# A change to a kernel

A Trainium2 kernel in raw Bass. Each change is traced through the code before it is run; then its result is given, and at the end why.

## The inputs

From the reference program:

~~~python
kernel_name = 'mk_xattn_ffn_d4_seqx_r8_530e8c'
~~~

The reference program's inputs, by name, type and shape:

~~~text
x: float32 [4, 256, 256]
itok_BxS_13_99985: int32 [4, 256]
ctx_2048: float32 [4, 256, 256]
L0_ffn_w1: float32 [682, 256]
L0_ffn_w3: float32 [682, 256]
L0_ffn_w2: float32 [256, 682]
L1_xattn_w: float32 [256]
L1_xattn_u: float32 [256]
L1_ffn_gate_weight: float32 [64, 256]
L1_ffn_inv_mapping: int32 [8, 8]
L1_ffn_mask_up_W: float32 [8, 256, 8]
L1_ffn_gate_W: float32 [8, 176, 256]
L1_ffn_gate_qa: float32 [8, 8, 8, 256]
L1_ffn_gate_qb: float32 [8, 8, 176, 8]
L1_ffn_gate_scale: float32 [8, 176]
L1_ffn_up_W: float32 [8, 176, 256]
L1_ffn_up_qa: float32 [8, 8, 8, 256]
L1_ffn_up_qb: float32 [8, 8, 176, 8]
L1_ffn_up_scale: float32 [8, 176]
L1_ffn_down_W: float32 [8, 256, 176]
L1_ffn_down_qa: float32 [8, 8, 8, 176]
L1_ffn_down_qb: float32 [8, 8, 256, 8]
L1_ffn_down_scale: float32 [8, 256]
L1_ffn_sh_gate_W: float32 [352, 256]
L1_ffn_sh_up_W: float32 [352, 256]
L1_ffn_sh_down_W: float32 [256, 352]
L2_xattn_Wq: float32 [256, 256]
L2_xattn_bq: float32 [256]
L2_xattn_Wkv: float32 [256, 512]
L2_xattn_bkv: float32 [512]
L2_xattn_Wp: float32 [256, 256]
L2_xattn_bp: float32 [256]
L2_ffn_w1: float32 [704, 256]
L2_ffn_w2: float32 [704, 256]
L2_ffn_w3: float32 [256, 704]
L3_xattn_Wq: float32 [256, 256]
L3_xattn_Wg: float32 [256, 256]
L3_xattn_bg: float32 [256]
L3_xattn_Wkv: float32 [512, 256]
L3_xattn_Wo: float32 [256, 256]
L3_ffn_gate_w: float32 [1024, 256]
L3_ffn_up_w: float32 [1024, 256]
L3_ffn_down_w: float32 [256, 1024]
~~~

## The kernel

This version passes the check below. Parts that the changes do not touch are left out, as marked.

~~~python
from contextlib import ExitStack
import math
import concourse.bass as bass
from concourse import mybir
ALU = mybir.AluOpType
ACT = mybir.ActivationFunctionType
AX = mybir.AxisListType
F32 = mybir.dt.float32
BF16 = mybir.dt.bfloat16
I32 = mybir.dt.int32
I16 = mybir.dt.int16
F16 = mybir.dt.float16
F32R = mybir.dt.float32r
P = 128
D = 256
KC = D // P
BATCH = 4
SEQ = 256
TOK = BATCH * SEQ
TT = TOK // P
HALF = 512
TH = TOK // HALF
TOKENS_PER_EXPERT = 12500 // 4
NF = 8
NK = 8
NR = 8
NE = NF * NK
# ... lines 28 to 31 left out
GATES = NE + NF
# ... lines 33 to 44 left out
def build(nc, a, out, stop=None):
# ... lines 46 to 49 left out
    with ExitStack() as ctx:
        def sb(name, shape, dt=F32):
            return ctx.enter_context(nc.sbuf_tensor(name, shape, dt))
        def sem(name):
            return ctx.enter_context(nc.semaphore(name))
        ps = ctx.enter_context(nc.psum_tensor("ps", [P, 8, 512], F32))
        x_t = sb("x_t", [P, KC, TOK])
        xn_t = sb("xn_t", [P, KC, TOK])
        xc = sb("xc", [P, TH, KC, HALF])
        sq = sb("sq", [P, KC, HALF])
# ... lines 60 to 63 left out
        act_buf = sb("act_buf", [P, 2, HALF])
        hid_buf = sb("hid_buf", [P, 2, HALF])
# ... lines 66 to 71 left out
        with nc.sbuf_tensor("arena", [P, ARENA * 256], F32) as arena:
            pass
        split_names = []
        def over_arena(words, at):
            name = f"arena_split{len(split_names)}"
            split_names.append(name)
            with ExitStack() as place:
                if at:
                    place.enter_context(nc.sbuf_tensor(name + "_before", [P, at], F32))
                return place.enter_context(nc.sbuf_tensor(name, [P, words], F32R))
        class Cut:
            def __init__(self, kb):
                self.at = int(kb * 256)
            def __call__(self, shape, dt=F32, parts=P):
                n = 1
                for s in shape:
                    n *= s
                words = n if dt in (F32, I32, F32R) else (n + 1) // 2
                if dt == F32R:
                    self.at = -(-self.at // 8) * 8
                    words = -(-words // 8) * 8
                    v = over_arena(words, self.at)[0:parts, 0:n]
                else:
                    v = arena[0:parts, self.at:self.at + words]
                self.at += words
                assert self.at <= ARENA * 256, self.at / 256
                if dt not in (F32, F32R):
                    v = v.bitcast(dt)
                if len(shape) > 1:
                    names = "abcd"[:len(shape)]
                    v = v.rearrange(f"p ({' '.join(names)}) -> p {' '.join(names)}",
                                    **{c: s for c, s in zip(names[1:], shape[1:])})
                return v
# ... lines 105 to 107 left out
        tid = c([TOK], I32)
# ... lines 109 to 116 left out
        c = Cut(0)
        xn_parts = {"l0": [c([KC, TOK], F32R) for _ in range(2)]}
        hid_parts = {"l0": c([3, 2, HALF], F32R)}
        assert c.at / 256 <= 34
        c = Cut(ARENA - 24 - 18)
# ... lines 122 to 126 left out
        c = Cut(75.5)
        w_l1 = [c([3, D]), c([3, D]), c([KC, H1])]
        wt_l1 = [c([KC, H1]), c([KC, H1]), c([3, D])]
        gw_nat = c([D])
# ... lines 131 to 147 stand in the diff
        assert c.at / 256 <= late_at
        c = Cut(45.0625)
        slots = []
        for _ in range(2):
            slots.append(dict(
# ... lines 153 to 161 left out
        tern_tmp2 = Cut(45.0625)([6 * D])
        c = Cut(0)
        wk = dict(w=c([KC]), u=c([KC]), **{n: c([KC, 2, SEQ + 1]) for n in ("o", "p", "q")},
# ... lines 165 to 175 stand in the diff
        moe.update(xe_parts=c([TH, 2, KC, HALF], F32R))
        part_weights(slots[0])
        assert c.at / 256 <= 45.25
        c = Cut(0)
# ... lines 180 to 182 left out
        q_s = c([HEADS, TOK], BF16)
        k_s = c([HEADS, TOK], BF16)
# ... lines 185 to 187 left out
        v_t = xc[:, :, :, :].rearrange("p h k t -> p (h k t)").rearrange("p (k t) -> p k t", k=KC)
        vn_t = sq[:, :, :].rearrange("p k t -> p (k t)").bitcast(BF16).rearrange("p (k t) -> p k t", k=KC)
# ... lines 190 to 227 left out
        c = Cut(0)
# ... lines 229 to 231 left out
        xq_t = c([KC, TOK])
        h_tok = c([2, H3])
        h_act = c([H3])
# ... lines 235 to 243 stand in the diff
        x_ready = sem("x_ready")
        ln_mean, ln_xc, ln_sq, ln_var, ln_sd, ln_diag, ln_rows, xn_ready = (sem(n) for n in (
            "ln_mean", "ln_xc", "ln_sq", "ln_var", "ln_sd", "ln_diag", "ln_rows", "xn_ready"))
        hid_ready, act_ready, gated, hid_used, y_ready = (sem(n) for n in (
            "hid_ready", "act_ready", "gated", "hid_used", "y_ready"))
        xn_high, xn_low, hid_high, hid_low = (sem(n) for n in ("xn_high", "xn_low", "hid_high", "hid_low"))
        tern_part, tern_sum = sem("tern_part"), sem("tern_sum")
        mx_step = sem("mx_step")
        exp_in, exp_out = sem("exp_in"), sem("exp_out")
        wk_d, wk_g, wk_decay, wk_in, wk_mix, wk_den, wk_inv = (sem(n) for n in (
# ... lines 254 to 265 stand in the diff
        vn_ready, vn_turned, v_copied = sem("vn_ready"), sem("vn_turned"), sem("v_copied")
        att_s, att_max, att_bias, att_exp, att_v, att_o_used, att_pe_turned, att_pe_copied = (
            sem(n) for n in ("att_s", "att_max", "att_bias", "att_exp", "att_v", "att_o_used", "att_pe_turned",
                             "att_pe_copied"))
        att_t = [sem(f"att_t{i}") for i in range(7)]
        att_rz = sem("att_rz")
        ot_turned, ot_copied, att_done = sem("ot_turned"), sem("ot_copied"), sem("att_done")
        lx_kv, lx_min_r, lx_exp_r, lx_kf, lx_v, lx_sum, lx_bd = (sem(n) for n in (
            "lx_kv", "lx_min_r", "lx_exp_r", "lx_kf", "lx_v", "lx_sum", "lx_bd"))
        lx_qg, lx_qmin_r, lx_act, lx_qf, lx_att, lx_or, lx_x = (sem(n) for n in (
            "lx_qg", "lx_qmin_r", "lx_act", "lx_qf", "lx_att", "lx_or", "lx_x"))
        xt_turned, xt_copied, xq_ready, xq_turned, xq_copied = (sem(n) for n in (
            "xt_turned", "xt_copied", "xq_ready", "xq_turned", "xq_copied"))
        res_copied = sem("res_copied")
        m_gu, m_act, m_mul, m_h, m_ht, m_htc, m_o, m_res = (sem(n) for n in (
            "m_gu", "m_act", "m_mul", "m_h", "m_ht", "m_htc", "m_o", "m_res"))
        stored = [sem("stored_even"), sem("stored_odd")]
# ... lines 283 to 347 left out
        def part_of(name, part):
            g0, g1 = marks[name]
# ... lines 350 to 387 left out
        l0 = std_ffn("l0", wt_l0, H0)
        l1 = std_ffn("l1", wt_l1, H1)
        l2 = std_ffn("l2", wt_l2, H2)
        unit = split_unit = 0
# ... lines 392 to 425 left out
        def tok(h):
            return slice(h * HALF, (h + 1) * HALF)
# ... lines 428 to 445 left out
        def _(sp):
            sp.dma_start(x_nat, a["x"].rearrange("b (c p) d -> p (b c) d", p=P)).then_inc(load["x"], 16)
            sp.dma_start(ctx_nat, a["ctx_2048"].rearrange("b (c p) d -> p (b c) d", p=P)).then_inc(load["ctx"], 16)
            sp.dma_start(tid, a["itok_BxS_13_99985"].rearrange("b s -> (b s)").partition_broadcast(P)
                         ).then_inc(load["tid"], 16)
            def rows_in(dst, src, s):
                full = src.shape[0] // P
                sp.dma_start(dst[:, 0:full, :], src[0:full * P, :].rearrange("(c p) d -> p c d", p=P)).then_inc(s, 16)
                if src.shape[0] % P:
                    sp.dma_start(dst[0:src.shape[0] % P, full, :], src[full * P:, :]).then_inc(s, 16)
            for w, n in zip(w_l0, ("L0_ffn_w1", "L0_ffn_w3", "L0_ffn_w2")):
                rows_in(w, a[n], load["l0"])
            for w, n in zip(w_l1, ("L1_ffn_sh_gate_W", "L1_ffn_sh_up_W", "L1_ffn_sh_down_W")):
                rows_in(w, a[n], load["l1"])
            sp.dma_start(gw_nat[0:NE, :], a["L1_ffn_gate_weight"]).then_inc(load["mu"], 16)
            for k in range(KC):
                sp.dma_start(mu_nat[:, k], a["L1_ffn_mask_up_W"][:, k * P:(k + 1) * P, :].rearrange("f p k -> p f k")
                             ).then_inc(load["mu"], 16)
            sp.dma_start(inv_row[0:NE], a["L1_ffn_inv_mapping"].rearrange("f k -> (f k)").partition_broadcast(NE)
                         ).then_inc(load["inv"], 16)
            for w, n in zip(w_l2, ("L2_ffn_w1", "L2_ffn_w2", "L2_ffn_w3")):
                rows_in(w, a[n], load["l2"])
            for w, n in zip(w_l3, ("L3_ffn_gate_w", "L3_ffn_up_w", "L3_ffn_down_w")):
                rows_in(w, a[n], load["l3"])
# ... lines 470 to 476 stand in the diff
                        ("L1_ffn_gate_W", "L1_ffn_gate_qb", "L1_ffn_gate_qa", "L1_ffn_gate_scale"),
                        ("L1_ffn_up_W", "L1_ffn_up_qb", "L1_ffn_up_qa", "L1_ffn_up_scale"))):
                    r0 = 64 * j
                    go(b["main"][:, j, :], a[w][f1, 0:P].rearrange("f p d -> p (f d)"))
                    go(b["rest"][r0:r0 + REST], a[w][f1, P:INNER].rearrange("f p d -> p (f d)"))
                    go(b["qa"][r0:r0 + 64], a[qa][f1].rearrange("f k r d -> (f k r) d"))
                    go(b["qb"][:, r0:r0 + 64].rearrange("p (k r) -> p k r", k=NK),
                       a[qb][f1, :, 0:P, :].rearrange("f k p r -> p (f k) r"))
                    go(b["qb_rest"][r0:r0 + REST, r0:r0 + 64].rearrange("p (k r) -> p k r", k=NK),
                       a[qb][f1, :, P:INNER, :].rearrange("f k p r -> p (f k) r"))
                    go(b["s_main"][:, j:j + 1], a[sc][f1, 0:P].rearrange("f p -> p f"), True)
                    go(b["s_rest"][r0:r0 + REST], a[sc][f1, P:INNER].rearrange("f p -> p f"), True)
                down = a["L1_ffn_down_W"][f1].rearrange("f (c p) d -> p (f c) d", p=P)
                go(b["d"][:, :, PACK:], down[:, :, 0:P])
                go(b["d"][:, :, 64:PACK], down[:, :, P:INNER])
                dqa = a["L1_ffn_down_qa"][f1].rearrange("f k r d -> (f k r) d")
                go(b["dqa"][0:64, PACK:], dqa[:, 0:P])
                go(b["dqa"][0:64, 64:PACK], dqa[:, P:INNER])
                for i in range(KC):
                    go(b["d"][:, i, 0:64].rearrange("p (k r) -> p k r", k=NK),
                       a["L1_ffn_down_qb"][f1, :, i * P:(i + 1) * P, :].rearrange("f k p r -> p (f k) r"))
                go(b["s_down"], a["L1_ffn_down_scale"][f1].rearrange("f (c p) -> p (f c)", p=P), True)
            sp.wait_ge(x_ready, 2 * LN["wkv"] + 2)
# ... lines 500 to 519 stand in the diff
                             allow_slow_non_contiguous=True).then_inc(load["l2x"], 16)
            sp.dma_start(att_small["bpp"], a["L2_xattn_bp"].rearrange("(k p) -> p k", p=P),
                             allow_slow_non_contiguous=True).then_inc(load["l2x"], 16)
            for u in range(UNITS):
                if by_pe(u):
                    continue
                sp.wait_ge(att_exp, u + 1)
                if u >= 8:
                    sp.wait_ge(att_v, u - 7)
                sp.dma_start_transpose(att_yt[:, u % 8].bitcast(BF16), att_y[:, u % 4, :].bitcast(BF16)
                                       ).then_inc(att_t[u % 8], 16)
            sp.wait_ge(x_ready, 2 * LN["l2"] + 2)
# ... lines 532 to 536 left out
            for t in range(TT):
                sp.wait_ge(m_res, t + 1)
                sp.dma_start(rows[t], res[:, t % 2, :]).then_inc(stored[t % 2], 16)
            for s in stored:
                sp.wait_ge(s, 16 * TT // 2)
        @block.gpsimd
        def _(pool):
            made = 0
            def step(ins):
                nonlocal made
                made += 1
                ins.then_inc(pool_step, 1)
                pool.wait_ge(pool_step, made)
# ... lines 550 to 552 left out
            step(pool.affine_select(out=ident[:, :], in_=ones[:, :], compare_op=ALU.is_equal, fill=0.0, base=0,
                                    pattern=[[-1, P]], channel_multiplier=1))
            step(pool.tensor_copy(ident_b[:, :], ident[:, :]))
            pool.sem_inc(const_ready, 1)
            hm = head_mask[:, :].rearrange("p (a b) -> p a b", a=P // HD)
            on = ones[:, :].rearrange("p (a b) -> p a b", a=P // HD)
            step(pool.affine_select(out=hm, in_=on, compare_op=ALU.is_ge, fill=0.0, base=0,
# ... lines 560 to 585 stand in the diff
                step(pool.memset(b["rest"], 0.0))
                step(pool.memset(b["qb_rest"], 0.0))
                step(pool.memset(b["dqa"], 0.0))
                step(pool.memset(b["s_rest"], 0.0))
            pool.sem_inc(slots_clear, 1)
        @block.tensor
        def _(pe):
            def mm(o, l, r, start, stop):
                return pe.matmul(o, l, r, start=start, stop=stop)
            def ln_mean_of(name, h):
# ... lines 596 to 598 left out
                if name == "l2x":
                    pe.wait_ge(moe_x, 2 * NF + h)
# ... lines 601 to 674 left out
            def ternary(n):
# ... lines 676 to 678 left out
                mm(ps[:, 7, 0:6], ones[:, :], tern_s[n - 1][:, 0:6], True, True).then_inc(tern_sum, 1)
# ... lines 680 to 703 left out
            def turn_first(f, s):
                b = slots[s]
                pe.wait_ge(moe_fixed, f + 1)
# ... lines 707 to 709 left out
                turned(P, 1, 256, b["dqa"][0:64, PACK:]).then_inc(moe_turn_a, 1)
# ... lines 711 to 713 left out
                last.then_inc(moe_turn_d, 1)
            def turn_second(f, s):
# ... lines 716 to 719 left out
                turned(P, 1, 384, b["qb_rest"][0:PACK]).then_inc(moe_turn_a, 1)
# ... lines 721 to 724 left out
                last.then_inc(moe_turn_d, 1)
# ... lines 726 to 732 left out
            def logits():
                pe.wait_ge(xn_ready, 2 * LN["l1"] + 2)
# ... lines 735 to 760 left out
            ffn(l1, norm_and_router)
            turn_first(0, 0)
            pe.wait_ge(rt_gt, 1)
            for t in range(TT):
                last = pe.transpose(ps[0:GATES, 6 + t // 4, (t % 4) * P:(t % 4 + 1) * P], rt["gt"][:, t, :], ident[:, :])
            last.then_inc(rt_gatest, 1)
            pe.wait_ge(moe_ev_act, 1)
            pe.wait_ge(moe_ev_dve, 1)
            turn_second(0, 0)
            pe.wait_ge(moe_ev_act, 2)
            pe.wait_ge(moe_ev_dve, 2)
# ... lines 772 to 795 stand in the diff
                    for i, j in ((0, 0), (0, 1), (1, 0)):
                        last = mm(o, w[:, i, k * m:(k + 1) * m], moe["xe_parts"][:, h, j, k, :],
                                  start and k == 0 and i == j, stop and k == KC - 1 and i == 1)
                return last
            def codes(f, s, h):
                n = f * 2 + h
                if h == 0:
                    pe.wait_ge(moe_ev_act, f * 2 + 1)
                    pe.wait_ge(moe_ev_dve, f * 2 + 1)
                pe.wait_ge(moe_xl, n + 1)
                in_parts(ps[:, 0, :], slots[s]["qaT"], h, True, True).then_inc(moe_a, 1)
            def inner(f, s, h, last_expert):
                n = f * 2 + h
                b, aw = slots[s], moe["aw"]
                if h == 0:
                    pe.wait_ge(moe_ev_act, f * 2 + 2)
                if h == 0:
                    pe.wait_ge(moe_ev_dve, f * 2 + 2)
                elif not last_expert:
                    pe.wait_ge(moe_ev_dve, f * 2 + 3)
# ... lines 816 to 818 left out
                pe.wait_ge(moe_aw, n + 1)
                mm(ps[:, 2, :], b["qbT"][0:64, :], aw[0:64, :], False, True).then_inc(moe_h, 1)
                mm(ps[:, 3, :], b["qbT"][64:128, :], aw[64:128, :], False, True).then_inc(moe_h, 1)
                mm(ps[0:PACK, 4, :], b["qb_restT"], aw, False, True).then_inc(moe_h, 1)
            def down_codes(f, s, h):
                n = f * 2 + h
                pe.wait_ge(moe_hg, n * 2 + 2)
                mm(ps[0:64, 2, :], slots[s]["dqaT"], moe["h"], True, False)
                mm(ps[0:64, 2, :], slots[s]["dqa_restT"][64:PACK, :], moe["pack"][64:PACK, :], False, True
                   ).then_inc(moe_ad, 1)
            def result_first(f, s, h):
                n = f * 2 + h
                pe.wait_ge(moe_x, n + 1)
                for o in range(KC):
                    mm(ps[:, 5 + o, :], slots[s]["dT"][:, o * P:(o + 1) * P], moe["h"], True, False)
            def result_second(f, s, h):
                n = f * 2 + h
                pe.wait_ge(moe_awd, n + 1)
                for o in range(KC):
                    last = mm(ps[:, 5 + o, :], slots[s]["packT"][0:PACK, o * P:(o + 1) * P], moe["pack"][0:PACK, :],
                              False, True)
                last.then_inc(moe_y, 1)
            def unit(f, s, h, final):
                ahead = (f, s, 1) if h == 0 else (f + 1, 1 - s, 0)
                inner(f, s, h, final)
# ... lines 844 to 850 stand in the diff
                if not final:
                    pe.wait_ge(moe_xe, f * 2 + (h + 2))
                    (turn_first, turn_second)[h](f + 1, 1 - s)
                result_first(f, s, h)
                if not final or h == 0:
                    codes(*ahead)
                else:
                    ln_var_of("l2x", 0)
# ... lines 859 to 869 stand in the diff
            pe.wait_ge(load["l2w"], 16 * 4)
            pe.wait_ge(xn_ready, 2 * LN["l2x"] + 1)
            for n in range(2 * TT):
# ... lines 873 to 887 left out
                mm(o, ones[0:1, :], row, False, True).then_inc(pj_ready, 1)
# ... lines 889 to 1030 left out
            def tokens_turned_back(src, h, done=None):
                for k in range(KC):
                    if done is not None:
                        pe.wait_ge(*done(2 * h + k))
# ... lines 1035 to 1097 left out
        def _(act):
            def ln_sq_of(name, h):
# ... lines 1100 to 1103 left out
                act.activation(ln_sq_tile(name, h), xc[:, h], ACT.Square).then_inc(ln_sq, 1)
# ... lines 1105 to 1109 left out
            def ln_high(name, h):
                if name in SPLIT:
                    act.wait_ge(xn_ready, 2 * LN[name] + h + 1)
                    act.activation(xn_parts[name][0][:, :, tok(h)], xn_t[:, :, tok(h)], ACT.Copy).then_inc(xn_high, 1)
# ... lines 1114 to 1203 left out
            ffn(l1, ACT.Silu, None, norm_and_router)
            def copy_first(f, s):
                b = slots[s]
                act.wait_ge(moe_turn_a, f * 2 + 1)
                act.activation(b["qaT"][:, 0, :], ps[:, 1, 0:256], ACT.Copy)
                act.activation(b["dqa_restT"][0:PACK], ps[0:PACK, 1, 320:384], ACT.Copy)
                act.activation(b["dqaT"], ps[:, 1, 256:320], ACT.Copy).then_inc(moe_ev_act, 1)
            def copy_second(f, s):
                b = slots[s]
                act.wait_ge(moe_turn_a, f * 2 + 2)
                act.activation(b["restT"][:, 0, :], ps[:, 1, 0:KC * PACK], ACT.Copy)
                act.activation(b["qbT"], ps[:, 1, 256:384], ACT.Copy)
                act.activation(b["qb_restT"], ps[:, 1, 384:384 + PACK], ACT.Copy).then_inc(moe_ev_act, 1)
            copy_first(0, 0)
# ... lines 1218 to 1232 stand in the diff
            def unit(f, s, h, final):
                n = f * 2 + h
                act.wait_ge(moe_h, n * 3 + 1)
                act.activation(moe["s"][:, 0, :], ps[:, 2, :], ACT.Silu).then_inc(moe_s, 1)
                act.wait_ge(moe_h, n * 3 + 3)
# ... lines 1238 to 1257 stand in the diff
                t = n % TT
                if n == 1:
                    ln_sq_of("l2x", 1)
# ... lines 1261 to 1263 left out
                if n < TT:
                    act.activation(k_tok[:, t, :], ps[:, n % 4, 0:D], ACT.Copy).then_inc(pj_used, 1)
                else:
                    act.activation(q_tok[:, t, :], ps[:, n % 4, 0:D], ACT.Copy, scale=1.0 / math.sqrt(HD)
# ... lines 1268 to 1328 left out
            for n in range(4, 8):
                h, k = divmod(n - 4, 2)
                act.wait_ge(xt_turned, n + 1)
                act.activation(x_tok[:, 4 * h:4 * h + 4, k * P:(k + 1) * P],
                               ps[:, n - 4, :].rearrange("p (t d) -> p t d", t=4), ACT.Copy).then_inc(res_copied, 1)
            for n in range(4):
                h, k = divmod(n, 2)
                act.wait_ge(xq_turned, n + 1)
                act.activation(xq_t[:, k, tok(h)], ps[:, 4 + k, :], ACT.Copy).then_inc(xq_copied, 1)
# ... lines 1338 to 1342 left out
            def hidden_copied(t):
# ... lines 1344 to 1346 left out
                act.activation(hq_t[:, t % 2].rearrange("p a b -> p (a b)").rearrange("p (a b) -> p a b", a=2), ps[:, 4:6, :],
                               ACT.Copy).then_inc(m_htc, 1)
# ... lines 1349 to 1354 left out
        def _(dve):
            made = 0
            def step(ins):
                nonlocal made
                made += 1
                ins.then_inc(dve_step, 1)
                dve.wait_ge(dve_step, made)
            TS, TTN, STT = dve.tensor_scalar, dve.tensor_tensor, dve.scalar_tensor_tensor
# ... lines 1363 to 1369 left out
            def ln_diag_of(name, h):
# ... lines 1371 to 1375 left out
                TTN(rsd_diag[:, :, :], ident[:, :].unsqueeze(1).to_broadcast([P, 4, P]),
                    rsd[:, h, :].unsqueeze(2).to_broadcast([P, 4, P]), ALU.mult).then_inc(ln_diag, 1)
# ... lines 1378 to 1387 left out
            def ln_low(name, h):
                if name in SPLIT:
                    dve.wait_ge(xn_high, 2 * SPLIT[name] + h + 1)
                    high, low = xn_parts[name]
                    TTN(low[:, :, tok(h)], xn_t[:, :, tok(h)], high[:, :, tok(h)], ALU.subtract).then_inc(xn_low, 1)
# ... lines 1393 to 1398 left out
            def ffn(s, gate, y_scale=None, between=None, lead=None):
                at = ln_steps(s["n"])
                for h in range(TH):
# ... lines 1402 to 1404 left out
                    for i in range(s["n"]):
# ... lines 1406 to 1412 left out
                        gate(h, i, r, act_buf[0:r, u % 2, :], ps[0:r, 2 * (u % 2), :], ps[0:r, 2 * (u % 2) + 1, :],
                             hid_buf[0:r, u % 2, :]).then_inc(gated, 1)
# ... lines 1415 to 1489 left out
            dve.wait_ge(load["tid"], 16)
# ... lines 1491 to 1504 left out
            def maxima(n):
# ... lines 1506 to 1512 left out
                STT(W["e1"], o0, w, kk, ALU.add, ALU.subtract).then_inc(wk_d, 1)
                STT(W["e3"], kk, u, o0, ALU.add, ALU.subtract).then_inc(wk_g, 1)
# ... lines 1515 to 1534 left out
            def quotient(h):
# ... lines 1536 to 1540 left out
                TTN(x_t[:, :, tok(h)], x_t[:, :, tok(h)], W["e3"], ALU.subtract).then_inc(x_ready, 1)
            dve.wait_ge(load["wku"], 32)
# ... lines 1543 to 1566 left out
            def fold_scales(f, s, round_):
                b = slots[s]
                dve.wait_ge(load[f"moe{s}"], round_ * SLOT_LOADED + SLOT_LOADED)
# ... lines 1570 to 1575 left out
                TTN(v, v, b["s_down"].unsqueeze(2).to_broadcast([P, KC, 64]), ALU.mult).then_inc(moe_fixed, 1)
            def copy_first(f, s):
                b = slots[s]
                dve.wait_ge(moe_turn_d, f * 2 + 1)
                dve.tensor_copy(b["mainT"][:, 0, :], ps[:, 3, :]).then_inc(moe_high, 1)
                dve.wait_ge(moe_high, f + 1)
                TTN(b["mainT"][:, 1, :], ps[:, 3, :], b["mainT"][:, 0, :], ALU.subtract)
                dve.wait_ge(moe_ev_act, f * 2 + 1)
                TTN(b["qaT"][:, 1, :], ps[:, 1, 0:256], b["qaT"][:, 0, :], ALU.subtract).then_inc(moe_ev_dve, 1)
            def copy_second(f, s):
                b = slots[s]
                dve.wait_ge(moe_turn_d, f * 2 + 2)
                dve.tensor_copy(b["dT"], ps[:, 3, 0:256])
                dve.tensor_copy(b["packT"][0:PACK], ps[0:PACK, 3, 256:512])
                dve.wait_ge(moe_ev_act, f * 2 + 2)
                TTN(b["restT"][:, 1, :], ps[:, 1, 0:KC * PACK], b["restT"][:, 0, :], ALU.subtract
                    ).then_inc(moe_ev_dve, 1)
            ln_xc_of("l1", 1)
# ... lines 1594 to 1604 stand in the diff
            step(TS(iv[:, 1, :], iv[:, 0, :], 0.0, float(NE), ALU.is_lt, ALU.mult))
            step(TTN(iv[:, 0, :], iv[:, 0, :], iv[:, 1, :], ALU.add))
            step(TS(iv[:, 2, :], iv[:, 0, :], 0.0, float(NE - 1), ALU.max, ALU.min))
            dve.wait_ge(const_ready, 1)
            step(TS(esel[0:NE, :], iv[:, 2, :], e_col[0:NE, :], None, ALU.is_equal))
# ... lines 1610 to 1612 left out
            def norm_and_router(i):
                if i == 0:
                    ln_diag_of("l1", 1)
                if i == 1:
                    ln_xn_of("l1", 1)
# ... lines 1618 to 1623 left out
            def top_experts(h):
# ... lines 1625 to 1636 left out
                STT(R["wd"], R["mr"][:, :, 0:NE], -2.0, R["sc"][:, :, 0:NE], ALU.is_equal, ALU.mult).then_inc(rt_wd, 1)
            ffn(l1, gate_std, None, norm_and_router, top_experts)
            dve.wait_ge(rt_flat, 1)
            fl, fm = (R[n].rearrange("p t (f k) -> p (t f) k", k=NK) for n in ("fl", "fm"))
            step(dve.tensor_copy(R["fl"], ps[:, 6, :].rearrange("p (t e) -> p t e", e=NE)))
            step(dve.tensor_reduce(R["gt"][:, :, NE:GATES], R["fl"].rearrange("p t (f k) -> p t f k", k=NK), AX.X, ALU.add))
            step(TS(R["fm"], R["fl"], 0.0, -1e9, ALU.is_equal, ALU.mult))
            step(TTN(R["fm"], R["fm"], R["fl"], ALU.add))
            step(dve.tensor_reduce(R["gmx"], fm, AX.X, ALU.max))
            step(TTN(fm, fm, b3(R["gmx"], NK), ALU.subtract))
# ... lines 1647 to 1649 left out
            step(dve.tensor_reduce(R["gmx"], fm, AX.X, ALU.add))
            step(dve.reciprocal(R["gmx"], R["gmx"]))
            TTN(R["gt"][:, :, 0:NE].rearrange("p t (f k) -> p t f k", k=NK),
# ... lines 1653 to 1664 stand in the diff
                    dve.wait_ge(moe_xl, f * 2 + h)
                TTN(moe["xe"], ps[:, 0:2, :], xn_t[:, :, tok(h)], ALU.add).then_inc(moe_xe, 1)
            def x_low(f, s, h):
                dve.wait_ge(moe_xh, f * 2 + (h + 1))
                parts = moe["xe_parts"]
                TTN(parts[:, h, 1], moe["xe"], parts[:, h, 0], ALU.subtract).then_inc(moe_xl, 1)
# ... lines 1671 to 1678 stand in the diff
                    at += 1
                    ins.then_inc(mx_step, 1)
                    dve.wait_ge(mx_step, unit * 9 + at)
                at = 0
                v = w_l3_all[:, bass.ds(unit * 2, 2), :].rearrange("p a b -> p (a b)").rearrange(
                    "p (a b) -> p a b", b=MX_BLOCK)
# ... lines 1685 to 1692 stand in the diff
                dve.wait_ge(moe_s, n * 2 + 1)
                TTN(M["h"], M["h"], M["s"][:, 0, :], ALU.mult).then_inc(moe_hg, 1)
                v = M["pack"][64:PACK, :]
                dve.wait_ge(moe_h, n * 3 + 3)
                TTN(v, ps[64:PACK, 4, :], M["sr"][64:PACK, h, :], ALU.mult).then_inc(moe_sm, 1)
                dve.wait_ge(moe_sm, n * 2 + 2)
                dve.wait_ge(moe_s, n * 2 + 2)
                TTN(v, v, M["s"][64:PACK, 1, :], ALU.mult).then_inc(moe_hg, 1)
                ahead = (f, s, 1) if h == 0 else (f + 1, 1 - s, 0)
                if not final or h == 0:
                    corrected(*ahead)
                else:
                    ln_xc_of("l2x", 0)
                dve.wait_ge(moe_ad, n + 1)
                TTN(M["pack"][0:64, :], ps[0:64, 2, :], M["wr"][0:64, h, :], ALU.mult).then_inc(moe_awd, 1)
                if not final or h == 0:
                    x_low(*ahead)
                if not final:
# ... lines 1711 to 1718 stand in the diff
                    ln_diag_of("l2x", 0)
                dve.wait_ge(moe_y, n + 1)
                TTN(x_t[:, :, tok(h)], ps[:, 5:7, :], x_t[:, :, tok(h)], ALU.add).then_inc(moe_x, 1)
                if h == 1 and round_ is not None:
# ... lines 1723 to 1739 stand in the diff
                for h in range(TH):
                    unit(f, f % 2, h, f == NF - 1, None)
                    for i in TERN2[(f - NF + 2) * TH + h]:
                        tern2(i)
            dve.sem_inc(weights_fixed, 1)
            ln_xn_of("l2x", 0)
            A = att_small
# ... lines 1747 to 1753 left out
            def split_heads(is_q, h):
# ... lines 1755 to 1757 left out
                amax, inv = A["amax"][:, half], A["inv"][:, half]
# ... lines 1759 to 1792 left out
            TS(vn_t, v_t, ROUND, None, ALU.subtract).then_inc(vn_ready, 1)
# ... lines 1794 to 1825 left out
            for n in range(4):
                h, k = divmod(n, 2)
                dve.wait_ge(ot_turned, n + 1)
                TS(o_t[:, k, tok(h)], ps[:, n, :], A["sv"][:, k:k + 1], None, ALU.mult).then_inc(ot_copied, 1)
# ... lines 1830 to 1847 left out
            for t in range(TT):
# ... lines 1849 to 1854 left out
                TS(lx_min[:, t % 2, :], ps[:, t % 2, 0:D], 0.0, None, ALU.min).then_inc(lx_min_r, 1)
# ... lines 1856 to 1956 left out
~~~

## The check

Each version is built for the chip and then run in the instruction-level simulator with its race detector on. The run must end, and the outputs must be finite and agree with the reference within bounds. A version can fail by a data race, a semaphore race, a deadlock, NaN or inf, wrong values, a read of memory that it has not written, or a refusal by the build. The simulator fills memory that was never written with NaN and refuses most reads of bytes that still belong to an earlier tile.

## Change 1, to the kernel above

~~~diff
--- before.py
+++ after.py
@@ -131,17 +131,12 @@
         gw_t = c([KC, NE])
         mu_nat = c([KC, NF, NK])
         mu_t = c([D])
-        rep = c([P])
-        sc_rep = c([P])
-        group_mask = c([NF])
         inv_row = c([NE], I32)
         inv_f = c([3, NE])
         e_col = c([1])
         esel = c([NE])
-        gate_parts = c([2, TOK], F32R)
         mu_parts = c([2, D], F32R)
-        rep_r = c([P], F32R)
-        sc_rep_r = c([P], F32R)
+        mu_s = c([NF, D], F32R)
         mx_pow = c([2 * D])
         mx_sc = c([2, 2 * D // MX_BLOCK])
         tern_s.append(c([32]))
@@ -165,11 +160,16 @@
                   **{n: c([TH, KC, 2, SEQ]) for n in ("e1", "e2", "e3", "e4")})
         assert c.at / 256 <= 45.0625
         c = Cut(0)
-        masked = Cut(0)([2, 2, TOK], F32R)
+        gates = [dict(wr=c([TH, HALF]), sr=c([TH, HALF])), dict(wr=act_buf[:, :, :], sr=hid_buf[:, :, :])]
+        for b in gates:
+            b["w"] = c([TOK], F32R)
+        gate_full = sq[:, :, :].rearrange("p k t -> p (k t)")
+        gate_high, gate_low = (t[:, :, :].bitcast(F32R) for t in (act_buf, hid_buf))
+        c = Cut(0)
         rt = dict(mx=c([TT]), sum=c([TT]), e=c([TT, NE]), sc=c([TT, NE + 2]), top=c([TT, 8]),
                   mr=c([TT, NE + 2]), wd=c([TT, NE]), wdT=c([TOK]), fl=c([TT, NE]), fm=c([TT, NE]),
                   gmx=c([TT * NF]), gt=c([TT, GATES]))
-        moe = dict(xe=xc[:, 0], s=xc[:, 1], h=sq[:, 0, :], pack=sq[:, 1, :], wr=act_buf[:, :, :], sr=hid_buf[:, :, :],
+        moe = dict(xe=xc[:, 0], s=xc[:, 1], h=sq[:, 0, :], pack=sq[:, 1, :],
                    aw=c([HALF]))
         c.at = -(-c.at // 8) * 8
         sq_after_moe = arena[:, c.at:c.at + KC * HALF].rearrange("p (k t) -> p k t", k=KC)
@@ -235,9 +235,13 @@
         hq_t = c([2, 8, P])
         x_tok = c([TT, D])
         res = c([2, D])
+        gate_dram = nc.dram_tensor("gate_dram", (NF, TOK), F32, kind="Internal").ap()
+        spread_dram = nc.dram_tensor("spread_dram", (NE * NR, TOK), F32, kind="Internal").ap()
+        part_dram = nc.dram_tensor("part_dram", (2, NE, TOK), F32, kind="Internal").ap()
+        mu_dram = nc.dram_tensor("mu_dram", (2, NE, D), F32, kind="Internal").ap()
         dve_step, act_step, pool_step = sem("dve_step"), sem("act_step"), sem("pool_step")
         const_ready = sem("const_ready")
-        load = {n: sem("load_" + n) for n in ("ctx", "x", "tid", "l0", "l1", "mu", "wku", "inv", "moe0", "moe1",
+        load = {n: sem("load_" + n) for n in ("ctx", "x", "tid", "l0", "l1", "mu", "wku", "inv", "moe0", "moe1", "gates0", "gates1", "mu_s",
                                                "l2w", "l2x", "l2", "l3x", "bg", "l3")}
         turned, evac_act, evac_dve = sem("turned"), sem("evac_act"), sem("evac_dve")
         weights_fixed = sem("weights_fixed")
@@ -254,12 +258,14 @@
             "wk_d", "wk_g", "wk_decay", "wk_in", "wk_mix", "wk_den", "wk_inv"))
         rt_logits, rt_wd, rt_wdt, rt_wdt_sb, rt_flat, rt_gt, rt_gatest, rt_gates_sb = (sem(n) for n in (
             "rt_logits", "rt_wd", "rt_wdt", "rt_wdt_sb", "rt_flat", "rt_gt", "rt_gatest", "rt_gates_sb"))
-        moe_masked, moe_fixed, moe_turn_a, moe_turn_d, moe_ev_act, moe_ev_dve, slots_clear = (sem(n) for n in (
-            "moe_masked", "moe_fixed", "moe_turn_a", "moe_turn_d", "moe_ev_act", "moe_ev_dve", "slots_clear"))
+        mu_split, mu_out, gate_parted, gate_out, gate_spread = (sem(n) for n in (
+            "mu_split", "mu_out", "gate_parted", "gate_out", "gate_spread"))
+        moe_fixed, moe_turn_a, moe_turn_d, moe_ev_act, moe_ev_dve, slots_clear = (sem(n) for n in (
+            "moe_fixed", "moe_turn_a", "moe_turn_d", "moe_ev_act", "moe_ev_dve", "slots_clear"))
         moe_xh, moe_xl, moe_high = sem("moe_xh"), sem("moe_xl"), sem("moe_high")
-        (moe_mu, moe_wrm, moe_srm, moe_xe, moe_wr, moe_sr, moe_a, moe_aw, moe_h, moe_s, moe_sm, moe_hg, moe_ad,
+        (moe_mu, moe_xe, moe_a, moe_aw, moe_h, moe_s, moe_sm, moe_hg, moe_ad,
          moe_awd, moe_y, moe_x) = (sem(n) for n in (
-             "moe_mu", "moe_wrm", "moe_srm", "moe_xe", "moe_wr", "moe_sr", "moe_a", "moe_aw", "moe_h", "moe_s",
+             "moe_mu", "moe_xe", "moe_a", "moe_aw", "moe_h", "moe_s",
              "moe_sm", "moe_hg", "moe_ad", "moe_awd", "moe_y", "moe_x"))
         pj_ready, pj_used, v_ready, qk_split, head_turned, head_copied = (sem(n) for n in (
             "pj_ready", "pj_used", "v_ready", "qk_split", "head_turned", "head_copied"))
@@ -470,7 +476,7 @@
             def load_slot(f, s):
                 b = slots[s]
                 done = load[f"moe{s}"]
-                f1 = bass.ds(f, 1)
+                f1 = slice(f, f + 1)
                 def go(dst, src, columns=False):
                     sp.dma_start(dst, src, allow_slow_non_contiguous=columns).then_inc(done, 16)
                 for j, (w, qb, qa, sc) in enumerate((
@@ -500,20 +506,55 @@
             for n, d in (("L1_xattn_w", wk["w"]), ("L1_xattn_u", wk["u"])):
                 sp.dma_start(d, a[n].rearrange("(k p) -> p k", p=P),
                              allow_slow_non_contiguous=True).then_inc(load["wku"], 16)
+            def load_gates(f, s):
+                b, done = gates[s], load[f"gates{s}"]
+                for i, j in enumerate((0, 1, 0)):
+                    sp.dma_start(b["w"][NK * i:NK * (i + 1), :].bitcast(F32), part_dram[j, NK * f:NK * (f + 1), :]).then_inc(done, 16)
+                wr, sr = (b[n].rearrange("p h t -> p (h t)") for n in ("wr", "sr"))
+                for i in range(2):
+                    sp.dma_start(wr[64 * i:64 * (i + 1), :], spread_dram[64 * f:64 * (f + 1), :]).then_inc(done, 16)
+                sp.dma_start(sr, gate_dram[f, :].partition_broadcast(P)).then_inc(done, 16)
             sp.wait_ge(slots_clear, 1)
             load_slot(0, 0)
             load_slot(1, 1)
+            sp.wait_ge(mu_split, 1)
+            for j in range(2):
+                sp.dma_start(mu_dram[j], mu_parts[0:NE, j, :].bitcast(F32)).then_inc(mu_out, 16)
+            sp.wait_ge(mu_out, 32)
+            for i, j in enumerate((0, 1, 0)):
+                sp.dma_start(mu_s[NK * i:NK * (i + 1)].bitcast(F32),
+                             mu_dram[(0, 0, 1)[i]].rearrange("(f k) d -> k f d", k=NK)).then_inc(load["mu_s"], 16)
+            def spread(f0, f1):
+                sp.dma_start(spread_dram[64 * f0:64 * f1, :].rearrange("(m r) t -> m r t", r=NR),
+                             gate_full[NK * f0:NK * f1, :].unsqueeze(1).to_broadcast([NK * (f1 - f0), NR, TOK])
+                             ).then_inc(gate_spread, 16)
+            sp.wait_ge(rt_gates_sb, 1)
+            spread(0, 1)
+            sp.dma_start(gate_dram, gate_full[NE:GATES, :]).then_inc(gate_out, 16)
+            for j, v in enumerate((act_buf, hid_buf)):
+                sp.wait_ge(gate_parted, j + 1)
+                sp.dma_start(part_dram[j], v[0:NE].rearrange("p h t -> p (h t)")).then_inc(gate_out, 16)
+            spread(1, NF)
+            sp.wait_ge(gate_out, 48)
+            sp.wait_ge(gate_spread, 16)
+            load_gates(0, 0)
+            sp.wait_ge(gate_spread, 32)
+            load_gates(1, 1)
             sp.wait_ge(x_ready, 2 * LN["l1"] + 4)
             bkv = a["L2_xattn_bkv"]
             for d, w in ((wkv2, a["L2_xattn_Wkv"]), (wq2, a["L2_xattn_Wq"])):
                 sp.dma_start(d, w.rearrange("(k p) n -> p k n", p=P)).then_inc(load["l2w"], 16)
             sp.dma_start(bq_row, a["L2_xattn_bq"].unsqueeze(0)).then_inc(load["l2w"], 16)
             sp.dma_start(bk_row, bkv[0:D].unsqueeze(0)).then_inc(load["l2w"], 16)
-            with sp.Fori(1, NF // 2) as pair:
-                for s in range(2):
-                    sp.wait_ge(moe_turn_a, pair * 4 + (2 * s - 2))
-                    sp.wait_ge(moe_turn_d, pair * 4 + (2 * s - 2))
-                    load_slot(pair * 2 + s, s)
+            for f in range(2, NF):
+                s = f % 2
+                sp.wait_ge(moe_turn_a, 2 * f - 2)
+                sp.wait_ge(moe_turn_d, 2 * f - 2)
+                load_slot(f, s)
+                sp.wait_ge(moe_mu, 2 * f - 2)
+                sp.wait_ge(moe_awd, 2 * f - 2)
+                sp.wait_ge(moe_sm, 4 * f - 4)
+                load_gates(f, s)
             sp.wait_ge(moe_x, 2 * NF + 1)
             sp.dma_start(wp2, a["L2_xattn_Wp"].rearrange("(k p) n -> p k n", p=P)).then_inc(load["l2x"], 16)
             sp.dma_start(att_small["bvp"], bkv[D:2 * D].rearrange("(k p) -> p k", p=P),
@@ -560,26 +601,8 @@
                                     pattern=[[-HD, P // HD], [0, HD]], channel_multiplier=1))
             step(pool.affine_select(out=hm, in_=hm, compare_op=ALU.is_ge, fill=0.0, base=HD - 1,
                                     pattern=[[HD, P // HD], [0, HD]], channel_multiplier=-1))
-            g0 = group_mask[0:NE, :]
-            step(pool.memset(group_mask, 1.0))
-            step(pool.affine_select(out=g0, in_=g0, compare_op=ALU.is_ge, fill=0.0, base=0,
-                                    pattern=[[-NK, NF]], channel_multiplier=1))
-            step(pool.affine_select(out=g0, in_=g0, compare_op=ALU.is_ge, fill=0.0, base=NK - 1,
-                                    pattern=[[NK, NF]], channel_multiplier=-1))
-            g1 = group_mask[NE:GATES, :]
-            step(pool.affine_select(out=g1, in_=g1, compare_op=ALU.is_equal, fill=0.0, base=0,
-                                    pattern=[[-1, NF]], channel_multiplier=1))
-            step(pool.memset(sc_rep[0:NE, :], 0.0))
-            step(pool.memset(sc_rep[NE:GATES, :], 1.0))
-            step(pool.memset(rep[0:NE, :], 0.0))
-            step(pool.memset(rep[NE:GATES, :], 0.0))
-            rp = rep[0:NE, :].rearrange("p (a k r) -> p a k r", a=2, k=NK)
-            for m in range(NF):
-                step(pool.affine_select(out=rp, in_=rp, compare_op=ALU.not_equal, fill=1.0, base=-NK * m,
-                                        pattern=[[0, 2], [-1, NK], [0, NR]], channel_multiplier=1))
             step(pool.iota(e_col[0:NE, :], pattern=[[0, 1]], base=0, channel_multiplier=1,
                            allow_small_or_imprecise_dtypes=True))
-            step(pool.memset(mu_t[NE:GATES, :], 0.0))
             pool.sem_inc(const_ready, 1)
             pool.wait_ge(x_ready, 2 * LN["wkv"] + 2)
             for b in slots:
@@ -772,24 +795,15 @@
             pe.wait_ge(rt_gates_sb, 1)
             pe.wait_ge(x_ready, 2 * LN["l1"] + 4)
             def correction(f, s, h):
-                n = f * 2 + h
-                g = [masked[0:GATES, s, j, tok(h)] for j in range(2)]
+                if f == 0 and h == 0:
+                    pe.wait_ge(load["mu_s"], 16 * 3)
                 if h == 0:
-                    pe.wait_ge(moe_masked, f + 1)
+                    pe.wait_ge(load[f"gates{s}"], 16 * 6 * (f // 2 + 1))
                     pe.wait_ge(moe_ev_act, f * 2 + 1)
-                if not (isinstance(f, int) and n == 0):
-                    pe.wait_ge(moe_sr, n)
-                mm(ps[:, 7, :], rep_r[0:GATES, :], g[0], True, False)
-                mm(ps[:, 7, :], rep_r[0:GATES, :], g[1], False, True).then_inc(moe_wrm, 1)
                 for o in range(KC):
-                    high, low = (mu_parts[0:GATES, j, o * P:(o + 1) * P] for j in range(2))
-                    mm(ps[:, o, :], high, g[0], True, False)
-                    mm(ps[:, o, :], high, g[1], False, False)
-                    last = mm(ps[:, o, :], low, g[0], False, True)
+                    last = mm(ps[:, o, :], mu_s[0:3 * NK, f, o * P:(o + 1) * P], gates[s]["w"][0:3 * NK, tok(h)],
+                              True, True)
                 last.then_inc(moe_mu, 1)
-                pe.wait_ge(moe_wr, n + 1)
-                mm(ps[:, 7, :], sc_rep_r[0:GATES, :], g[0], True, False)
-                mm(ps[:, 7, :], sc_rep_r[0:GATES, :], g[1], False, True).then_inc(moe_srm, 1)
             def in_parts(o, w, h, start, stop):
                 m = w.shape[2] // KC
                 for k in range(KC):
@@ -844,7 +858,6 @@
                 if not final or h == 0:
                     correction(*ahead)
                 else:
-                    pe.wait_ge(moe_sr, 2 * NF)
                     ternary(2)
                     ln_mean_of("l2x", 0)
                 down_codes(f, s, h)
@@ -859,11 +872,7 @@
                 result_second(f, s, h)
             correction(0, 0, 0)
             codes(0, 0, 0)
-            with pe.Fori(0, NF // 2 - 1) as pair:
-                for s in range(2):
-                    for h in range(TH):
-                        unit(pair * 2 + s, s, h, False)
-            for f in (NF - 2, NF - 1):
+            for f in range(NF):
                 for h in range(TH):
                     unit(f, f % 2, h, f == NF - 1)
             ln_rows_of("l2x", 0)
@@ -1218,15 +1227,10 @@
             act.wait_ge(exp_in, 2)
             act.activation(rt["fm"], rt["fm"], ACT.Exp).then_inc(exp_out, 1)
             act.wait_ge(rt_gatest, 1)
-            act.activation(gate_parts[0:GATES, 0, :].rearrange("p (a b) -> p a b", a=2), ps[0:GATES, 6:8, :],
+            act.activation(gate_full[0:GATES].rearrange("p (a b) -> p a b", a=2), ps[0:GATES, 6:8, :],
                            ACT.Copy).then_inc(rt_gates_sb, 1)
+            act.activation(gate_high[0:GATES], ps[0:GATES, 6:8, :], ACT.Copy).then_inc(gate_parted, 1)
             copy_second(0, 0)
-            def spread(f, s, h):
-                n = f * 2 + h
-                act.wait_ge(moe_wrm, n + 1)
-                act.activation(moe["wr"][:, h, :], ps[:, 7, :], ACT.Copy).then_inc(moe_wr, 1)
-                act.wait_ge(moe_srm, n + 1)
-                act.activation(moe["sr"][:, h, :], ps[:, 7, :], ACT.Copy).then_inc(moe_sr, 1)
             def x_high(f, s, h):
                 act.wait_ge(moe_xe, f * 2 + (h + 1))
                 act.activation(moe["xe_parts"][:, h, 0], moe["xe"], ACT.Copy).then_inc(moe_xh, 1)
@@ -1238,20 +1242,14 @@
                 act.activation(moe["s"][64:PACK, 1, :], ps[0:REST, 4, :], ACT.Silu).then_inc(moe_s, 1)
                 if not final or h == 0:
                     ahead = (f, s, 1) if h == 0 else (f + 1, 1 - s, 0)
-                    spread(*ahead)
                     x_high(*ahead)
                 if not final:
                     (copy_first, copy_second)[h](f + 1, 1 - s)
                 elif h:
                     ln_sq_of("l2x", 0)
                     ln_sd_of("l2x", 0)
-            spread(0, 0, 0)
             x_high(0, 0, 0)
-            with act.Fori(0, NF // 2 - 1) as pair:
-                for s in range(2):
-                    for h in range(TH):
-                        unit(pair * 2 + s, s, h, False)
-            for f in (NF - 2, NF - 1):
+            for f in range(NF):
                 for h in range(TH):
                     unit(f, f % 2, h, f == NF - 1)
             for n in range(2 * TT):
@@ -1594,11 +1592,9 @@
             fold_scales(0, 0, 0)
             dve.wait_ge(*copied(marks["small"][1] - 1))
             dve.wait_ge(const_ready, 2)
-            g = slice(0, GATES)
-            dve.tensor_copy(rep_r[g], rep[g])
-            dve.tensor_copy(sc_rep_r[g], sc_rep[g])
+            g = slice(0, NE)
             step(dve.tensor_copy(mu_parts[g, 0], mu_t[g]))
-            step(TTN(mu_parts[g, 1], mu_t[g], mu_parts[g, 0], ALU.subtract))
+            TTN(mu_parts[g, 1], mu_t[g], mu_parts[g, 0], ALU.subtract).then_inc(mu_split, 1)
             dve.wait_ge(load["inv"], 16)
             iv = inv_f[0:NE]
             step(dve.tensor_copy(iv[:, 0, :], inv_row[0:NE]))
@@ -1653,12 +1649,8 @@
                 R["fm"].rearrange("p t (f k) -> p t f k", k=NK),
                 R["gmx"].rearrange("p (t f) -> p t f", f=NF).unsqueeze(3).to_broadcast([P, TT, NF, NK]),
                 ALU.mult).then_inc(rt_gt, 1)
-            dve.wait_ge(rt_gates_sb, 1)
-            step(TTN(gate_parts[0:GATES, 1, :].rearrange("p (a b) -> p a b", a=2), ps[0:GATES, 6:8, :],
-                     gate_parts[0:GATES, 0, :].rearrange("p (a b) -> p a b", a=2), ALU.subtract))
-            def mask_gates(f, s):
-                TS(masked[0:GATES, s], gate_parts[0:GATES], group_mask[0:GATES, bass.ds(f, 1)], None, ALU.mult
-                   ).then_inc(moe_masked, 1)
+            dve.wait_ge(gate_parted, 1)
+            TTN(gate_low[0:GATES], ps[0:GATES, 6:8, :], gate_high[0:GATES], ALU.subtract).then_inc(gate_parted, 1)
             def corrected(f, s, h):
                 dve.wait_ge(moe_mu, f * 2 + (h + 1))
                 if not (isinstance(f, int) and f * 2 + h == 0):
@@ -1671,8 +1663,9 @@
             def weighted_codes(f, s, h):
                 n = f * 2 + h
                 dve.wait_ge(moe_a, n + 1)
-                dve.wait_ge(moe_wr, n + 1)
-                TTN(moe["aw"], ps[:, 0, :], moe["wr"][:, h, :], ALU.mult).then_inc(moe_aw, 1)
+                if h == 0:
+                    dve.wait_ge(load[f"gates{s}"], 16 * 6 * (f // 2 + 1))
+                TTN(moe["aw"], ps[:, 0, :], gates[s]["wr"][:, h, :], ALU.mult).then_inc(moe_aw, 1)
             def mx_weights(unit):
                 def after(ins):
                     nonlocal at
@@ -1685,8 +1678,7 @@
                 after(mx_quant(v, mx_pow, mx_sc[:, 0, :], mx_sc[:, 1, :], 16, after))
             def unit(f, s, h, final, round_):
                 n = f * 2 + h
-                M = moe
-                dve.wait_ge(moe_sr, n + 1)
+                M = dict(moe, wr=gates[s]["wr"], sr=gates[s]["sr"])
                 dve.wait_ge(moe_h, n * 3 + 2)
                 TTN(M["h"], ps[:, 3, :], M["sr"][:, h, :], ALU.mult).then_inc(moe_sm, 1)
                 dve.wait_ge(moe_sm, n * 2 + 1)
@@ -1711,8 +1703,6 @@
                     (copy_first, copy_second)[h](f + 1, 1 - s)
                 if not final or h == 0:
                     weighted_codes(*ahead)
-                if not final and h == 0:
-                    mask_gates(f + 1, 1 - s)
                 if round_ is not None:
                     mx_weights(n)
                 if final and h:
@@ -1723,17 +1713,16 @@
                     fold_scales(f + 2, s, round_)
             dve.wait_ge(x_ready, 2 * LN["l1"] + 4)
             dve.sem_inc(moe_x, 1)
-            mask_gates(0, 0)
             copy_second(0, 0)
             dve.wait_ge(load["l3"], 16 * 3)
             fold_scales(1, 1, 0)
             corrected(0, 0, 0)
             x_low(0, 0, 0)
             weighted_codes(0, 0, 0)
-            with dve.Fori(0, NF // 2 - 1) as pair:
-                for s in range(2):
-                    for h in range(TH):
-                        unit(pair * 2 + s, s, h, False, pair + 1)
+            dve.wait_ge(gate_spread, 32)
+            for f in range(NF - 2):
+                for h in range(TH):
+                    unit(f, f % 2, h, False, f // 2 + 1)
             tern2 = ternary(w_l2, H2, tern_s[1], tern_tmp2, (load["l2"], 16 * 5), 2)
             TERN2 = {0: (0, 1), 1: (2,), 2: (3, 4), 3: ()}
             for f in (NF - 2, NF - 1):
~~~

### Trace

1. The hunks in order.
- Arena: `rep`, `sc_rep`, `group_mask`, `gate_parts`, `rep_r` and `sc_rep_r` go; `mu_s` [8, 256] F32R comes.
- `masked` gives way to two `gates` dicts. Slot 0's `wr`/`sr` sit at arena 0, slot 1's are `act_buf`/`hid_buf`, and both `w` are in the arena. `gate_full` is over `sq`, `gate_high`/`gate_low` over `act_buf`/`hid_buf`.
- Four internal DRAM tensors are added, with semaphores `gates0`, `gates1`, `mu_s`, `mu_split`, `mu_out`, `gate_parted`, `gate_out`, `gate_spread`. `moe_masked`, `moe_wrm`, `moe_srm`, `moe_wr`, `moe_sr` go.
- SP: `load_gates`, the mu round trip, `spread`, and an unrolled slot loop.
- Pool: mask building removed.
- PE: `correction` is one matmul per output chunk; bank 7 spreading goes; loop unrolled.
- ACT: writes `gate_full` and `gate_high`; `spread` goes.
- DVE: `mu_split`, `gate_low`, waits on `gates{s}` and `gate_spread` 32; loop unrolled.

2. Space. Removed: 128+128+8+2048+128+128 = 2568 words; added: 8·256 = 2048. That Cut shrinks. `gates` takes 1024+1024+1024+1024 = 4096 words from 0, exactly the extent of the old `masked` (2·2·1024). `rt` sums to 8+8+512+528+64+528+512+1024+512+512+64+576 = 4848 words, so `aw` starts beyond the gates. No space fault.

3. Does slot 0 or `w` overwrite live `rt` data? `fm`, the highest tenant touched, ends at word 4208. Its last DVE read increments `rt_gt`; PE waits for that before the gate transposes, ACT waits `rt_gatest`, SP waits `rt_gates_sb`. `load_gates` comes after these, so the old tenants are finished.

4. Mu path. DVE writes `mu_parts[0:64]` and increments `mu_split`; the high part was completed by `step`. SP stores both halves, waits `mu_out` 32, the full total, then loads three groups of 8 rows. `mu_s` is high, high, low; `w` rows by `(0, 1, 0)` are high, low, high. The 24-row contraction gives hh + hl + lh, the old three products. PE waits 48 on `mu_s`, three DMAs. Counts agree, and rows 64 to 71, no longer zeroed, are not read.

5. Spread shape. `gate_full[8*f0:8*f1]` broadcast over 8 goes to rows `(m r)`. For f=0, rows 0 to 63 hold expert k at 8k+r, and two DMAs place them in partitions 0:64 and 64:128, as `rep` did with `a=2`. `sr` is the group row broadcast to 128 partitions. The repeated element is on the source, which the Trainium skill allows. Values are right once the DRAM rows have landed.

6. PSUM banks 6 and 7. ACT reads them into `gate_full` and `gate_high`, then increments `gate_parted` to 1; DVE waits 1, reads both, increments to 2. Could PE overwrite bank 6 early, since `dve.sem_inc(moe_x, 1)` does not signal completion of the subtraction? SP stores the low part only after `gate_parted` 2, waits `gate_out` 48, then fills `gates0`; PE waits `gates0` 96 before its first correction. That chain puts the DVE read before `result_first`. Bank 7 has no other reader until `ternary(2)`.

7. Old contents of the reused buffers. The l1 gate operations on `act_buf`/`hid_buf` precede DVE's `rt_gt`, and PE's hidden reads precede its gate transposes. DVE's `M["h"]` write into `sq` comes after `gate_spread` 32; the `gate_dram` read of `sq` is within `gate_out` 48, before `gates0`. Slot 1's load over `act_buf`/`hid_buf` follows `gate_out` 48. All are ordered.

8. Slot reuse for f=2, s=0: SP waits `moe_mu` 2, `moe_awd` 2, `moe_sm` 4. Unit f=0 gives exactly 2, 2, and 4. At f=5 it waits 8, 8, 16: units 0 to 3 give these. At f=7: 12, 12, 24, after unit 5. `load_gates` issues 3+2+1 = 6 DMAs, and waits are 96·(f//2+1). Two rounds on one `gates{s}` are never in flight together, because round 2 waits for `moe_mu`, whose matmuls waited for the whole first round.

9. Deadlock? `load_gates(f+1)` needs unit f-1; PE wants those gates in unit f, h=1. `load_slot(f+2)` needs turns of f, completed in unit f-1, and DVE asks for it at the end of unit f. For the start, DVE's `fold_scales(0, 0, 0)` before `mu_split` needs slot 0, already issued. No cycle appears.

10. Now `gate_spread`. SP issues `spread(0, 1)` with +16, then the gate stores, then `spread(1, NF)` with +16, and only then:
`sp.wait_ge(gate_out, 48)`
`sp.wait_ge(gate_spread, 16)`
`load_gates(0, 0)`.
Is there a wait for the first spread before the second is issued? Between them stand only `gate_parted` 1 and 2, from ACT and DVE, and DMAs on `gate_out`. Neither depends on the spread.

11. So two DMAs of one semaphore are in flight at a wait for half their total. The Trainium skill (DMA page, on increments of 16) states that each engine adds its own +1 and that such a wait can pass before the first DMA has landed because the second's completions fill the count; it also states that completion is not FIFO per issuer. The value 16 can be met by the increments of `spread(1, NF)`, wholly or partly. The small first transfer usually finishing earlier is not an order.

12. Consequence: `load_gates(0, 0)` reads `spread_dram[0:64]`, written by the first spread alone, and this wait does not order it. The later 32 waits are full totals and sound, and `gate_out`'s 48 is also a total. This one intermediate wait is the exception.

13. Remaining legality: `w` and `mu_s` are F32R filled through an F32 bitcast by SP, so no DMA cast occurs. The compute operands in PSUM are read by ACT and DVE only. Unrolled indices are plain integers. No certain build fault is visible.

14. The slots, counts and overlaps hold. The unresolved place is `sp.wait_ge(gate_spread, 16)`, which either spread's increments can meet. The ambiguity exists on every schedule and is a semaphore race, so a detector report of that kind is the forecast; a DRAM data race is the alternative name for it.

Verdict before the run: it fails with a semaphore race (chance of passing: 14 in 100).

### Result

The version failed with a semaphore race.

~~~text
SemaphoreRace: SP (I-140) waits for semaphore $169 gate_spread >= 16, which can be met by SP (I-131) (incremented it to 16) and also by SP (I-137) (incremented it to 32): on hardware the wait may pass after either.
~~~

## Trying a fix

Steps 10 and 11 found this fault: I-140 is `sp.wait_ge(gate_spread, 16)`, I-131 is `spread(0, 1)` and I-137 is `spread(1, NF)`. The repair must keep the second spread from starting until 16 is reached; moving that wait needs no new semaphore.

~~~diff
--- before.py
+++ after.py
@@ -535,7 +535,7 @@
                 sp.wait_ge(gate_parted, j + 1)
                 sp.dma_start(part_dram[j], v[0:NE].rearrange("p h t -> p (h t)")).then_inc(gate_out, 16)
+            sp.wait_ge(gate_spread, 16)
             spread(1, NF)
             sp.wait_ge(gate_out, 48)
-            sp.wait_ge(gate_spread, 16)
             load_gates(0, 0)
             sp.wait_ge(gate_spread, 32)
~~~

With the wait ahead of `spread(1, NF)`, only the first spread can supply 16, so `load_gates(0, 0)` reads landed rows. The total stays 32 for SP and DVE, and the first spread depends on nothing later, so no deadlock arises. The other new DMA waits use full totals or separated rounds. The main risk is a fault hidden behind this early stop, in the reused gate buffers or in left-out attention code. Chance of passing: 79 in 100.

The patched version passed the check.

The passing run confirms that 16 on `gate_spread` now comes only from `spread(0, 1)`, and that no hidden fault stopped the simulator; the patched version was not run on a chip. It cures the fault and keeps DRAM spreading. It gives up the overlap of the two spreads: the second is issued only after the first has landed. The word "must" before the patch was too strong: a semaphore of its own for each spread, or a wait for the full 32 before `load_gates(0, 0)`, would also order that read after the first spread (neither was run). The printed lines show no second place to mend.

## Why change 1 failed

The Trainium skill's DMA page gives the deciding rule: up to 16 engines finish independently, so completions of a second DMA can fill a count before the first has landed. Before the change, PE matmuls and ACT copies spread the gates, ordered by `moe_wrm`, `moe_wr`, `moe_srm` and `moe_sr`; no DMA took part.

The trace in hindsight. The forecast of the change was right: steps 10 and 11 hold and decide the case. The recount agrees: `rt` is 4848 words, `gates` 4096, and six DMAs per `load_gates` give 96. The result settles step 14's choice between a semaphore race and a DRAM data race as the first report. It does not itself confirm the later waits; the patched version, with the same slot loop and `gates0`/`gates1` counts, bears out steps 8 and 9 in the simulator.

To carry over. When two DMAs on one semaphore can be in flight together, check each wait below their sum: it does not show that the first has landed, even if that one is smaller and issued earlier.
